# A change to a kernel

A Trainium2 kernel in raw Bass. Each change is traced through the code before it is run; then its result is given, and at the end why.

## The inputs

From the reference program:

~~~python
kernel_name = 'mk_xattn_ffn_d1_seqx_r4_b34ea5'
~~~

The reference program's inputs, by name, type and shape:

~~~text
x: float32 [8, 256, 256]
ctx_1024: float32 [8, 77, 256]
L0_xattn_ln_gamma: float32 [256]
L0_xattn_ln_beta: float32 [256]
L0_xattn_w_q: float32 [256, 1024]
L0_xattn_w_kv: float32 [256, 2048]
L0_xattn_w_out: float32 [1024, 256]
L0_xattn_b_out: float32 [256]
L0_xattn_gate: float32 [1]
L0_ffn_w_gate: int32 [768, 256]
L0_ffn_w_up: int32 [768, 256]
L0_ffn_w_down: int32 [256, 768]
~~~

## The kernel

This version passes the check below. Parts that the changes do not touch are left out, as marked.

~~~python
from contextlib import ExitStack
import concourse.bass as bass
from concourse import mybir
F32 = mybir.dt.float32
F32R = mybir.dt.float32r
I32 = mybir.dt.int32
ACT = mybir.ActivationFunctionType
ALU = mybir.AluOpType
AXIS_X = mybir.AxisListType.X
P = 128
BANK = 512
HEADS = 16
EPS = 1e-5
RSQRT_SEED = 0x5F3759DF
HOISTED = 2
MISC_BANKS = (6, 7, 3)
SCORE_BANKS = (0, 1, 2)
LAST_BANKS = (1, 2, 4, 5, 0, 7)
LAST_X1T_BANKS = (0, 6)
LAST_DOWN_BANKS = (3, 6)
PE_ORDER = "T0 S2 T1 X1T S3 V0 XT G0 G1 G2 T2 G3 S0 T3 G4 G5 V1 S1 O0 O1 D0 D1".split()
DVE_ORDER = "LN1 M2 LN Z2 X1 M3 O0 H0 Z3 H1 H2 M0 H3 H4 O1 Z0 H5 M1 R0 Z1 R1 AG Y0 Y1".split()
ACT_ORDER = "Ta C0 C1 E2 X1 O0 X WO t0 t1 E3 t2 h0 C2 Tb t3 h1 C3 h2 t4 E0 h3 O1 h4 t5 h5 E1".split()
POOL_ORDER = "P2 Ta X h0 P3 B WO h1 h2 h3 h4 Tb P0 h5 P1 XS2".split()
SP_ORDER = "RES V LN WD OUT".split()
PE_END = "O0.7 O1.7 xa D0.7 ga0 ga1 ga2 ga3 ga4 ga5 xb D1.7 gb0 gb1 gb2 gb3 gb4 gb5 da db".split()
ACT_END = "xa ta0 ta1 ha0 ta2 ha1 ta3 ha2 ta4 ha3 ta5 xb ha4 tb0 ha5 tb1 hb0 tb2 hb1 tb3 hb2 tb4 hb3 tb5 hb4 hb5".split()
DVE_END = ("R0.7 na0 na1 na2 na3 na4 na5 na6 na7 na8 na9 na10 na11 la R1.7 xa nb0 nb1 nb2 Y0.7 nb3 nb4 Ha0 nb5 nb6 Ha1 nb7 nb8 Ha2 "
           "nb9 nb10 nb11 lb Ha3 Ha4 xb Ha5 Hb0 Y1.7 Hb1 Hb2 Hb3 Hb4 Hb5 ya yb").split()
POOL_END = "ha0 ha1 ha2 ha3 ha4 ha5 hb0 hb1 hb2 hb3 hb4 hb5".split()
PE_START = "v0 XT v1 v2 v3 S0 v4 FL S1 v5 v6 v7 v8 v9".split()
ACT_START = "Ta X v0 v1 v2 v3 Tb v4 E0 v5 TG E1 v6 v7 v8 v9".split()
DVE_START = "LN B0 B1 B2 BC M0 BR s4 M1 Z0 Z1 s5 s6 s7 BI".split()
POOL_START = "XS F0 F1 F2 Ta X Tb P0 P1".split()
ACT_TS = "1 3 5 6 8 10 12 13 15".split()
STATS_AFTER = "k2 w0 w1 k3 k4 w2 t2 t3".split()
V_BANKS = (4, 5, None, 2, 3, 4, 5, 4, 3, None)
FIRST_X = 4
CTX_FIRST = 3
WARM_UP = (8, 2)
EXACT = 4096.0
QUANT = 1.0 / 127.0
def xattn_ffn_kernel(nc, x, ctx_in, ln_gamma, ln_beta, w_q, w_kv, w_out, b_out, gate,
                     w_gate, w_up, w_down, out):
    B, S, D = x.shape
    K = ctx_in.shape[1]
    INNER = w_q.shape[1]
    DH = INNER // HEADS
    HID = w_gate.shape[0]
    DC = D // P
    NT = S // P
    IC = INNER // P
    FC = HID // P
    HK = HEADS * K
    HG = HEADS // 2
    HB = HG // 2
    CR = B * K
    RC = (CR + P - 1) // P
    HALF = B // 2
    HC = HALF * K
    SCALE = DH ** -0.5
    NU = 2 * NT
    GK = HG * K
    BK = HB * K
    Q = NT * P
    WP = 4
    WK_AT = (0, 1, 2, 4, 6, IC)
    VS = 4
    LN_STEPS = 2 + 9
    X_STEPS = 4 + 12
    assert HB * K <= BANK and DC == 2 and NT == 2 and 2 * DH == P and RC == VS + 1 and K <= P
    x_dram = x.rearrange("b (t p) d -> p b t d", p=P)
    out_dram = out.rearrange("b (t p) d -> p b t d", p=P)
    ctx_rows = ctx_in.rearrange("b k d -> (b k) d")
    v_scratch = nc.dram_tensor("v_scratch", (CR, INNER), F32, kind="Internal").ap()
    whole, weights_in, parts_in, before_loop = ExitStack(), ExitStack(), ExitStack(), ExitStack()
    with whole:
        def sem(name):
            return whole.enter_context(nc.semaphore(name))
        def sb(name, shape, dt=F32, where=whole):
            return where.enter_context(nc.sbuf_tensor(name, shape, dt))
        wo_hi = sb("wo_hi", [P, IC, D], F32R)
        wo_lo = sb("wo_lo", [P, IC, D], F32R)
        wv_hi = wo_hi[:].rearrange("p i d -> p (i d)").rearrange("p (c n) -> p c n", c=DC)
        wv_lo = wo_lo[:].rearrange("p i d -> p (i d)").rearrange("p (c n) -> p c n", c=DC)
        ident = sb("ident", [P, P])
        gamma = sb("gamma", [P, DC])
        beta = sb("beta", [P, DC])
        tgate = sb("tgate", [P, 1])
        bias = sb("bias", [P, D])
        consts = sb("consts", [P, 3, B * NT])
        mean1 = sb("mean1", [P, B * NT])
        rstd1 = sb("rstd1", [P, B * NT])
        largest = sb("largest", [P, 3])
        largest_row = sb("largest_row", [P, 1])
        largest_of_all = sb("largest_of_all", [1, 1])
        inexact = sb("inexact", [1, 1], I32)
        x_ln = sb("x_ln", [P, NT, D])
        x_hat = sb("x_hat", [P, NT, D])
        with weights_in:
            wv_raw = sb("wv_raw", [P, DC, INNER], where=weights_in)
            with ExitStack() as until_t:
                wqt_hi = sb("wqt_hi", [P, IC, D], F32R, where=until_t)
            wo_raw = sb("wo_raw", [P, IC, D], where=weights_in)
            stats1 = sb("stats1", [P, 2, 6], where=weights_in)
            mv1 = sb("mv1", [P, B * NT, 2], where=weights_in)
            var1 = sb("var1", [P, B * NT], where=weights_in)
            half1 = sb("half1", [P, B * NT], where=weights_in)
            tmp1 = sb("tmp1", [P, B * NT], where=weights_in)
        wg = sb("wg", [P, DC, HID], F32R)
        wu = sb("wu", [P, DC, HID], F32R)
        wd = sb("wd", [P, FC, D], F32R)
        with parts_in:
            ctx_raw = sb("ctx_raw", [P, RC, D], where=parts_in)
            wk_raw = sb("wk_raw", [P, DC, INNER], where=parts_in)
            wk_hi = sb("wk_hi", [P, DC, INNER], F32R, where=parts_in)
            wk_lo = sb("wk_lo", [P, DC, INNER], F32R, where=parts_in)
            wq_raw = sb("wq_raw", [P, DC, INNER], where=parts_in)
        t_all = sb("t_all", [P, DC, B, HK])
        with before_loop:
            wqt_lo = sb("wqt_lo", [P, IC, D], F32R, where=before_loop)
            kt_hi = sb("kt_hi", [P, IC, CR], F32R, where=before_loop)
            kt_lo = sb("kt_lo", [P, IC, CR], F32R, where=before_loop)
            sb("gap", [P, 160 + 2 * IC * D], where=before_loop)
            wg_raw = sb("wg_raw", [P, FC, D], where=before_loop)
            wu_raw = sb("wu_raw", [P, FC, D], where=before_loop)
            wd_raw = sb("wd_raw", [P, DC, HID], where=before_loop)
            ct_hi = sb("ct_hi", [P, DC, CR], F32R, where=before_loop)
            ct_lo = sb("ct_lo", [P, DC, CR], F32R, where=before_loop)
        t_hi = sb("t_hi", [P, DC, HK], F32R)
        t_lo = sb("t_lo", [P, DC, HK], F32R)
        xn = sb("xn", [P, DC, Q])
        xn_hi = sb("xn_hi", [P, DC, Q], F32R)
        xn_lo = sb("xn_lo", [P, DC, Q], F32R)
        probs = sb("probs", [P, NU, GK])
        top = sb("top", [P, NU, HG])
        total = sb("total", [P, NU, HG])
        v = sb("v", [K, INNER])
        with ExitStack() as after_t:
            v_out = sb("v_out", [P, VS, INNER], where=after_t)
            x_rooms = sb("x_rooms", [P, 4 * NT, D], where=after_t)
        pt = sb("pt", [K, HG, Q])
        o_hi = sb("o_hi", [P, IC, Q], F32R)
        o_lo = sb("o_lo", [P, IC, Q], F32R)
        with ExitStack() as raw_read:
            wu_t = sb("wu_t", [P, DC, HID], where=raw_read)
            wd_t = sb("wd_t", [P, FC, D], where=raw_read)
        h_hi = sb("h_hi", [P, FC, Q], F32R)
        h_lo = sb("h_lo", [P, FC, Q], F32R)
        x1_hat = sb("x1_hat", [P, NT, D])
        x2_hi = sb("x2_hi", [P, DC, Q], F32R)
        x2_lo = sb("x2_lo", [P, DC, Q], F32R)
        with ExitStack() as v_made:
            sb("slot", [P, NT, D], where=v_made)
            wg_t = sb("wg_t", [P, DC, HID], where=v_made)
        stream = sb("stream", [P, 2, NT, D])
        tanh_g = sb("tanh_g", [P, 2, Q])
        hid = sb("hid", [P, 2, Q])
        stats = sb("stats", [P, NT, 6])
        mv = sb("mv", [P, NT, 2])
        var_eps = sb("var_eps", [P, NT])
        rstd = sb("rstd", [P, NT])
        tmp = sb("tmp", [P, NT])
        spare = sb("spare", [P, 1])
        ps = whole.enter_context(nc.psum_tensor("ps", [P, 8, BANK], F32))
        ps_p = ps[:, 4:6, :]
        s_in = {n: sem(f"in_{n}") for n in "wq wv wo wg wu wd small".split()}
        s_ctx = [sem("in_ctx_first"), sem("in_ctx_rest")]
# ... lines 169 to 184 left out
        xln_in, xres_in, v_in, y_out = sem("xln_in"), sem("xres_in"), sem("v_in"), sem("y_out")
        scores_done, pt_done, pv_done = sem("scores_done"), sem("pt_done"), sem("pv_done")
        xt_done, x2t_done, gu_done = sem("xt_done"), sem("x2t_done"), sem("gu_done")
        down_done, proj_done = sem("down_done"), sem("proj_done")
        max_done, sub_done, sum_done, rec_done = sem("max_done"), sem("sub_done"), sem("sum_done"), sem("rec_done")
        olo_done, x2lo_done, gated, hid_done = sem("olo_done"), sem("x2lo_done"), sem("gated"), sem("hid_done")
        x1_done, stat_done, ln_step, x1hat_done = sem("x1_done"), sem("stat_done"), sem("ln_step"), sem("x1hat_done")
        aggr_done, spare_cleared = sem("aggr_done"), sem("spare_cleared")
        consts_set = sem("consts_set")
        xhat_done, y_done = sem("xhat_done"), sem("y_done")
        exp_done, pt_copied, ohi_done = sem("exp_done"), sem("pt_copied"), sem("ohi_done")
        thi_done, tanh_done, hhi_done = sem("thi_done"), sem("tanh_done"), sem("hhi_done")
        x2hi_done, xn_done, xnhi_done = sem("x2hi_done"), sem("xn_done"), sem("xnhi_done")
# ... lines 198 to 201 left out
        def last_user(b, name):
# ... lines 203 to 219 left out
            return None
        def wait(eng, s, value):
            if isinstance(value, int) and value <= 0:
                return
            eng.wait_ge(s, value)
# ... lines 225 to 253 left out
        def job_of(token):
            if token[0] == "v":
                return first_v + int(token[1:])
# ... lines 257 to 264 left out
        holder, before = {}, []
# ... lines 266 to 268 left out
        def evacuated(eng, n):
            if n in by_act:
                eng.wait_ge(s_act, by_act[n])
            if n in by_dve:
                eng.wait_ge(s_dve, by_dve[n])
        def residual_of(b, ago=0):
            return stream[:, (b + ago) % 2]
        def x_room(b):
            return x_ln[:] if b == 0 else x_rooms[:, (b - 1) % 4 * NT:((b - 1) % 4 + 1) * NT, :]
        def score_bank(b, u, r):
            return SCORE_BANKS[(2 * NU * b + 2 * u + r) % len(SCORE_BANKS)]
        def last(b):
            return isinstance(b, int) and b == B
        def hid_of(b, f):
            return t_all[:, 0, f, 0:Q] if last(b) else hid[:, f % 2, :]
        def tanh_of(b, f):
            return t_all[:, 1, f, 0:Q] if last(b) else tanh_g[:, f % 2, :]
        def gate_up_psum(b, f):
            return ps[:, LAST_BANKS[f], :] if last(b) else ps[:, bank[f"G{f}"], :]
        def tile(t):
            return slice(t * P, (t + 1) * P)
        def count_in_tile(t, f):
            return FC * (B - 1) + FC * t + f + 1
        def down_psum(b, t):
            return ps[:, LAST_DOWN_BANKS[t] if last(b) else bank[f"D{t}"], 0:D]
        def x1t_psum(t):
            return ps[:, LAST_X1T_BANKS[t], 0:DC * P].rearrange("p (c q) -> p c q", c=DC)
        def rows(r):
            return min(P, CR - r * P)
        def psum_of(n):
            j, b = jobs[n], banks_of(n)[0]
            if j[0] == "ctx":
                return ps[:, b, 0:DC * P].rearrange("p (c r) -> p c r", c=DC)[:, :, 0:rows(j[1])]
            if j[0] == "v":
                return ps[0:rows(j[1]), b, :]
            if j[0] == "k":
                return ps[:, b:b + 2, 0:HC]
            if j[0] == "t":
                return ps[:, b:b + 2, 0:HC].rearrange("p e (b k) -> p e b k", k=K)
            return ps[:, b, :].rearrange("p (c r) -> p c r", c=2)
        def v_slot(r):
            return r if r < VS else VS - 2
        def target(n):
            j = jobs[n]
            if j[0] == "v":
                return v_out[0:rows(j[1]), v_slot(j[1]), j[2] * BANK:(j[2] + 1) * BANK]
            if j[0] == "wg":
                return wg_t[:, :, j[1] * 2 * P:(j[1] + 1) * 2 * P]
            if j[0] == "wu":
                return wu_t[:, :, j[1] * 2 * P:(j[1] + 1) * 2 * P]
            if j[0] == "wd":
                return wd_t[:, 2 * j[1]:2 * j[1] + 2, :]
            return t_all[:, j[3], j[2] * HALF:(j[2] + 1) * HALF,
                         2 * j[1] * K:2 * (j[1] + 1) * K].rearrange("p b (e k) -> p e b k", e=2)
        def parts(n):
            j = jobs[n]
            if j[0] == "ctx":
                cols = slice(j[1] * P, j[1] * P + rows(j[1]))
                return [(psum_of(n), ct_hi[:, :, cols], ct_lo[:, :, cols])]
            if j[0] == "k":
                return [(psum_of(n), kt_hi[:, j[1], :].rearrange("p (n c) -> p n c", n=2),
                         kt_lo[:, j[1], :].rearrange("p (n c) -> p n c", n=2))]
            pairs = slice(2 * j[1], 2 * j[1] + 2)
            return [(psum_of(n), wqt_hi[:, pairs, :], wqt_lo[:, pairs, :])]
        def rsqrt(step, r, v, half, tmp):
            tt = nc.gpsimd.tensor_tensor
            n = v.shape[1]
            step(tt(half, v, consts[:, 1, 0:n], ALU.mult))
            step(nc.gpsimd.tensor_scalar(r.bitcast(I32), v.bitcast(I32), -0.5, RSQRT_SEED, ALU.mult, ALU.add))
            for _ in range(3):
                step(tt(tmp, r, r, ALU.mult))
                step(tt(tmp, tmp, half, ALU.mult))
                step(tt(tmp, tmp, consts[:, 2, 0:n], ALU.add))
                step(tt(r, tmp, r, ALU.mult))
        def start(order, stages):
            for name in order:
                part, fn, *args = stages.get(name, (None, None))
                if part == "start":
                    fn(*args)
                elif part == "next":
                    fn(0, *args)
                else:
                    stages["job"](job_of(name))
        def finish(order, stages):
            for token in order:
                name, _, b = token.partition(".")
                part, fn, *args = stages[name]
                if b:
                    fn(int(b), *args)
                else:
                    fn(*args)
# ... lines 360 to 374 left out
        def first_round(order, stages):
            body(order, stages, 0, ffn=False)
        def other_rounds(order, stages, later=()):
            for b in range(1, B - 1):
                body(order, stages, b)
            body(order, stages, B - 1, nxt=False, later=later)
        block = whole.enter_context(nc.Block())
        @block.sync
        def _(sp):
            def weights_in_place(i):
                if i == 1:
                    sp.wait_ge(s_wol, 1)
                if i == 2:
                    sp.wait_ge(s_ln, 2 * X_STEPS)
                for f in range(FC // 2):
                    evacuated(sp, first_f + i * FC // 2 + f)
                sp.dma_start((wg, wu, wd)[i][:].bitcast(F32), (wg_t, wu_t, wd_t)[i][:]).then_inc(s_wf[i], 16)
            def load_res(b):
                if isinstance(b, int) and b == 0:
                    sp.wait_ge(s_job, last_v + 1)
                if isinstance(b, int) and b == 1:
                    sp.wait_ge(s_wf[0], 16)
                if not (isinstance(b, int) and b < 2):
                    sp.wait_ge(y_out, 16 * (b - 1))
                sp.dma_start(residual_of(b), x_dram[:, b]).then_inc(xres_in, 16)
            def load_ln(n):
                if n < B:
                    sp.wait_ge(xhat_done, NT * n)
                    sp.dma_start(x_ln[:], x_dram[:, n]).then_inc(xln_in, 16)
            def store(b):
                if last(b):
                    for t in range(NT):
                        sp.wait_ge(y_done, NT * (b - 1) + t + 1)
                        sp.dma_start(out_dram[:, b - 1, t], residual_of(b, 1)[:, t]).then_inc(y_out, 16)
                    return
                sp.wait_ge(y_done, NT * b)
                sp.dma_start(out_dram[:, b - 1], residual_of(b, 1)).then_inc(y_out, 16)
            def load_v(n):
                if isinstance(n, int) and n == 1:
                    weights_in_place(0)
                    weights_in_place(1)
                    for s in s_vrow:
                        sp.wait_ge(s, 16)
                wait(sp, pv_done, NU * n)
                sp.dma_start(v[:], v_scratch.rearrange("(b k) n -> b k n", k=K)[n]).then_inc(v_in, 16)
            w_kv_rows = w_kv.rearrange("(c p) n -> p c n", p=P)
# ... lines 421 to 429 left out
            def load_room(b):
                sp.dma_start(x_room(b), x_dram[:, b]).then_inc(s_xs[(b - 1) % 4], 16)
# ... lines 432 to 465 left out
        def _(pe):
            mm = nc.tensor.matmul
            def job(n):
# ... lines 469 to 495 left out
                if kind == "wq":
                    if j[1] == 0:
                        pe.wait_ge(s_in["wq"], 16)
                    for a in range(2):
                        i = 2 * j[1] + a
                        for c in range(DC):
                            ins = nc.tensor.transpose(o[:, a, c * P:(c + 1) * P],
                                                      wq_raw[:, c, i * P:(i + 1) * P], ident[:])
                if kind == "t":
                    i, half, c = j[1:]
                    if half == 0 and c == 0:
                        evacuated(pe, jobs.index(("k", i)))
                        evacuated(pe, jobs.index(("wq", i // 2)))
                    cols = slice(half * HC, (half + 1) * HC)
                    ws = slice(c * P, (c + 1) * P)
                    terms = ((wqt_hi, kt_hi), (wqt_lo, kt_hi), (wqt_hi, kt_lo))
                    for at, (w, k) in enumerate(terms):
                        for e in range(2):
                            ds = slice(e * DH, (e + 1) * DH)
                            ins = mm(ps[:, banks_of(n)[e], 0:HC], w[ds, i, ws], k[ds, i, cols],
                                     start=at == 0, stop=at == len(terms) - 1)
                if kind == "v":
                    if n == first_v:
                        pe.wait_ge(s_wvl, 1)
                    cols = slice(j[2] * BANK, (j[2] + 1) * BANK)
                    rs = slice(j[1] * P, j[1] * P + rows(j[1]))
                    for c in range(DC):
                        mm(o, ct_hi[:, c, rs], wv_hi[:, c, cols], start=c == 0, stop=False)
                        mm(o, ct_hi[:, c, rs], wv_lo[:, c, cols], start=False, stop=False)
                        ins = mm(o, ct_lo[:, c, rs], wv_hi[:, c, cols], start=False, stop=c == DC - 1)
                if kind in ("wg", "wu", "wd"):
# ... lines 527 to 531 left out
                    for a in range(2):
                        for c in range(2):
                            if kind == "wd":
                                f = 2 * j[1] + a
                                ins = nc.tensor.transpose(o[:, a, c * P:(c + 1) * P],
                                                          wd_raw[:, c, f * P:(f + 1) * P], ident[:])
                            else:
                                raw = wg_raw if kind == "wg" else wu_raw
                                ins = nc.tensor.transpose(o[:, c, a * P:(a + 1) * P],
                                                          raw[:, 2 * j[1] + a, c * P:(c + 1) * P], ident[:])
                ins.then_inc(s_job, 1)
            def warm_up(at, times):
                for _ in range(times):
                    mm(ps[:, at, 0:P], ident[:], ident[:], start=True, stop=True)
            def transpose_largest():
                pe.wait_ge(s_row, 1)
                pe.wait_ge(xn_done, DC)
                nc.tensor.transpose(ps[0:1, bank["XT"], 0:P], largest_row[:], ident[:]).then_inc(s_rows, 1)
            pe.wait_ge(s_ident, 1)
            warm_up(7, WARM_UP[0])
# ... lines 552 to 555 left out
            def claim(b, name):
                if isinstance(b, int) and b < 0:
                    return
                user = last_user(b, name)
                if user:
                    pe.wait_ge(*user)
            def scores(b, u):
                g, t = divmod(u, NT)
                if u == 0:
                    pe.wait_ge(xnhi_done, b + 1)
                if t == 0:
                    pe.wait_ge(thi_done, 2 * b + g + 1)
                if isinstance(b, int) and b == 0 and u == 1:
                    evacuated(pe, first_v + V_BANKS.index(SCORE_BANKS[2]))
                qs = slice(t * P, (t + 1) * P)
                for r in range(2):
                    o = ps[:, score_bank(b, u, r), 0:BK]
                    wait(pe, sub_done, 2 * NU * b + 2 * u + r + 1 - len(SCORE_BANKS))
                    cols = slice((g * HG + r * HB) * K, (g * HG + (r + 1) * HB) * K)
                    for c in range(DC):
                        mm(o, xn_hi[:, c, qs], t_hi[:, c, cols], start=c == 0, stop=False)
                    if t == 0 and r == 0:
                        pe.wait_ge(tlo_done, 2 * b + g + 1)
                    for c in range(DC):
                        mm(o, xn_hi[:, c, qs], t_lo[:, c, cols], start=False, stop=False)
                    if u == 0 and r == 0:
                        pe.wait_ge(xnlo_done, b + 1)
                    for c in range(DC):
                        ins = mm(o, xn_lo[:, c, qs], t_hi[:, c, cols], start=False, stop=c == DC - 1)
                    ins.then_inc(scores_done, 1)
            def transpose_probs(b, g, t):
                u = NT * g + t
                pe.wait_ge(probs_done, NU * b + u + 1)
                if isinstance(b, int) and b == 0 and u == 0:
                    for at in (4, 5):
                        evacuated(pe, last_v - V_BANKS[::-1].index(at))
                for q in range(2):
                    m = 2 * t + q
                    if m < 2:
                        wait(pe, olo_done, NU * b + 2 * g + m - 1)
                    else:
                        pe.wait_ge(pt_copied, 8 * b + 4 * g + m - 1)
                    for h in range(HB):
                        hh = q * HB + h
                        ins = nc.tensor.transpose(ps_p[0:K, m % 2, h * P:(h + 1) * P],
                                                  probs[:, u, hh * K:(hh + 1) * K], ident[:])
                    ins.then_inc(pt_done, 1)
            def values(b, g):
                pe.wait_ge(pt_copied, 8 * b + 4 * g + 4)
                if g == 0:
                    pe.wait_ge(v_in, 16 * (b + 1))
                for i in range(2):
                    for pair in range(2):
                        for e in range(2):
                            h = 4 * i + 2 * pair + e
                            gh = g * HG + h
                            ins = mm(ps_p[e * DH:(e + 1) * DH, i, pair * Q:(pair + 1) * Q],
                                     v[:, gh * DH:(gh + 1) * DH], pt[:, h, :], start=True, stop=True)
                    ins.then_inc(pv_done, 1)
            def transpose_x(n):
                pe.wait_ge(xhat_done, NT * (n + 1))
                if isinstance(n, int) and n == 0:
                    evacuated(pe, last_t)
                if isinstance(n, int) and n == 1:
                    pe.wait_ge(s_flag, 1)
                claim(n - 1, "XT")
                for c in range(DC):
                    for t in range(NT):
                        ins = nc.tensor.transpose(ps[:, bank["XT"], c * Q + t * P:c * Q + (t + 1) * P],
                                                  x_hat[:, t, c * P:(c + 1) * P], ident[:])
                ins.then_inc(xt_done, 1)
            def transpose_x1(b):
                pe.wait_ge(x1hat_done, NT * b)
                for c in range(DC):
                    for t in range(NT):
                        ins = nc.tensor.transpose(ps[:, bank["X1T"], c * Q + t * P:c * Q + (t + 1) * P],
                                                  x1_hat[:, t, c * P:(c + 1) * P], ident[:])
                ins.then_inc(x2t_done, 1)
            def transpose_x1_tile(t):
                pe.wait_ge(x1hat_done, NT * (B - 1) + t + 1)
                if t == 1:
                    pe.wait_ge(x1_done, NT * B)
                for c in range(DC):
                    ins = nc.tensor.transpose(x1t_psum(t)[:, c, :], x1_hat[:, t, c * P:(c + 1) * P], ident[:])
                ins.then_inc(x2t_done, 1)
            def whole(ap, general):
                return ap.bitcast(F32) if general else ap
            def gate_up(b, f, general):
# ... lines 644 to 647 left out
                claim(b, f"G{f}")
                fs = slice(f * P, (f + 1) * P)
                o = gate_up_psum(b, f)
                for w, at in ((wg, 0), (wu, Q)):
# ... lines 652 to 658 left out
            def gate_up_tile(t, f, general):
# ... lines 660 to 663 left out
                elif LAST_BANKS[f] == bank["D0"]:
                    pe.wait_ge(y_done, NT * (B - 2) + 1)
                fs = slice(f * P, (f + 1) * P)
                o = gate_up_psum(B, f)
                for w, at in ((wg, t * P), (wu, Q + t * P)):
# ... lines 669 to 675 left out
            def down_tile(t, general):
                if t == 0:
                    pe.wait_ge(y_done, NT * (B - 1))
                o = ps[:, LAST_DOWN_BANKS[t], 0:D]
                for f in range(FC):
                    pe.wait_ge(hhi_done, count_in_tile(t, f))
                    mm(o, whole(h_hi[:, f, tile(t)], general), whole(wd[:, f, :], general), start=f == 0, stop=False)
                    pe.wait_ge(hlo_done, count_in_tile(t, f))
                    ins = mm(o, whole(h_lo[:, f, tile(t)], general), whole(wd[:, f, :], general), start=False, stop=f == FC - 1)
                ins.then_inc(down_done, 1)
# ... lines 686 to 699 left out
            def project(b, t):
# ... lines 701 to 703 left out
                o = ps[:, bank[f"O{t}"], 0:D]
                ts = slice(t * P, (t + 1) * P)
                for i in range(IC):
                    if t == 0 and i % 2 == 0:
                        pe.wait_ge(ohi_done, NU * b + i // 2 + 1)
                    mm(o, o_hi[:, i, ts], wo_hi[:, i, :], start=i == 0, stop=False)
                    mm(o, o_hi[:, i, ts], wo_lo[:, i, :], start=False, stop=False)
                    if t == 0 and i % 2 == 0:
                        pe.wait_ge(olo_done, NU * b + i // 2 + 1)
                    ins = mm(o, o_lo[:, i, ts], wo_hi[:, i, :], start=False, stop=i == IC - 1)
                ins.then_inc(proj_done, 1)
            def stages_of(general):
                stages = {"X1T": ("ffn", transpose_x1), "XT": ("next", transpose_x)}
                for u in range(NU):
                    stages[f"S{u}"] = ("next" if u < HOISTED else "now", scores, u)
                    stages[f"T{u}"] = ("now", transpose_probs, u // NT, u % NT)
# ... lines 720 to 735 left out
            inexact_here = pe.value_load(inexact[0:1, 0:1])
            with pe.If(inexact_here > 0):
                first_round(PE_ORDER, stages_of(True))
                other_rounds(PE_ORDER, stages_of(True), PE_END)
                finish(PE_END, stages_of(True))
            with pe.Else():
                first_round(PE_ORDER, stages_of(False))
                other_rounds(PE_ORDER, stages_of(False), PE_END)
                finish(PE_END, stages_of(False))
        @block.scalar
        def _(act):
            def copy(n):
                act.wait_ge(s_job, n + 1)
                if n < first_t:
                    for part in parts(n):
                        ins = nc.scalar.copy(part[1], part[0])
                    ins.then_inc(s_act, 1)
                else:
                    if jobs[n][0] == "v" and jobs[n][1] == VS:
                        act.wait_ge(s_vrow[v_slot(VS)], 16)
                    nc.scalar.copy(target(n), psum_of(n)).then_inc(s_act, 1)
            def wk_part(i):
                cols = slice(WK_AT[i] * P, WK_AT[i + 1] * P)
                act.wait_ge(s_wk[WK_AT[i] * WP // IC], 16)
                nc.scalar.copy(wk_hi[:, :, cols], wk_raw[:, :, cols]).then_inc(s_wkh, 1)
            def wout_hi():
                act.wait_ge(s_in["wo"], 16)
                act.wait_ge(s_job, last_v + 1)
                nc.scalar.copy(wo_hi[:], wo_raw[:]).then_inc(s_woh, 1)
            for n in act_jobs:
                if n < first_v:
                    copy(n)
                if jobs[n] == ("ctx", 0):
                    wk_part(0)
                if jobs[n] == ("ctx", CTX_FIRST - 1):
                    wk_part(1)
                if jobs[n][0] == "k" and jobs[n][1] < 3:
                    wk_part(jobs[n][1] + 2)
            def tanh_of_gate():
                act.wait_ge(s_in["small"], 64)
                nc.scalar.activation(tgate[:], tgate[:], ACT.Tanh).then_inc(s_tgate, 1)
            def exponentials(b, u):
                act.wait_ge(sub_done, 2 * (NU * b + u + 1))
                nc.scalar.activation(probs[:, u, :], probs[:, u, :], ACT.Exp, scale=SCALE).then_inc(exp_done, 1)
            def copy_pt(b, g, t):
                for q in range(2):
                    m = 4 * g + 2 * t + q
                    act.wait_ge(pt_done, 8 * b + m + 1)
                    if t == 0 and q == 0:
                        wait(act, pv_done, NU * b + 2 * g)
                        if isinstance(b, int) and b == 0 and g == 0:
                            for row in range(RC):
                                if v_slot(row) < 2:
                                    act.wait_ge(s_vrow[row], 16)
                    nc.scalar.copy(pt[:, q * HB:(q + 1) * HB, t * P:(t + 1) * P],
                                   ps_p[0:K, m % 2, :].rearrange("k (h q) -> k h q", h=HB)).then_inc(pt_copied, 1)
            def copy_o(b, g):
                for i in range(2):
                    n = 2 * g + i
                    act.wait_ge(pv_done, NU * b + n + 1)
                    if n == 0:
                        wait(act, proj_done, NT * b)
                        if isinstance(b, int) and b == 0:
                            for row in range(RC):
                                if v_slot(row) >= 2:
                                    act.wait_ge(s_vrow[row], 16)
                    nc.scalar.copy(o_hi[:, 2 * n:2 * n + 2, :],
                                   ps_p[:, i, :].rearrange("p (i q) -> p i q", i=2)).then_inc(ohi_done, 1)
            def split_t(n, g):
                if isinstance(n, int) and n == 0:
                    act.wait_ge(s_job, last_t + 1)
                    act.wait_ge(s_dve, max(by_dve[m] for m in by_dve if m <= last_t))
                    act.wait_ge(s_act, max(by_act[m] for m in by_act if m <= last_t))
                if not (isinstance(n, int) and n == 0):
                    act.wait_ge(scores_done, 2 * (NU * (n - 1) + NT * (g + 1)))
                    act.wait_ge(tlo_done, 2 * (n - 1) + g + 1)
                nc.scalar.copy(t_hi[:, :, g * GK:(g + 1) * GK],
                               t_all[:, :, n, g * GK:(g + 1) * GK]).then_inc(thi_done, 1)
            def affine_x(n):
                act.wait_ge(xt_done, n + 1)
                if isinstance(n, int) and n == 0:
                    act.wait_ge(s_in["small"], 64)
                if not (isinstance(n, int) and n == 0):
                    act.wait_ge(xnhi_done, n)
                    act.wait_ge(xnlo_done, n)
                for c in range(DC):
                    nc.scalar.activation(xn[:, c, :], ps[:, bank["XT"], c * Q:(c + 1) * Q], ACT.Identity,
                                         scale=gamma[:, c:c + 1], bias=beta[:, c:c + 1]).then_inc(xn_done, 1)
                act.wait_ge(xn_done, DC * (n + 1))
                if not (isinstance(n, int) and n == 0):
                    act.wait_ge(scores_done, 2 * NU * n)
                nc.scalar.copy(xn_hi[:], xn[:]).then_inc(xnhi_done, 1)
            def split_x2(b):
                act.wait_ge(x2t_done, b)
                nc.scalar.copy(x2_hi[:], ps[:, bank["X1T"], :].rearrange("p (c q) -> p c q", c=DC)).then_inc(x2hi_done, 1)
            def split_x2_tile(t):
                act.wait_ge(x2t_done, B + t)
                nc.scalar.copy(x2_hi[:, :, tile(t)], x1t_psum(t)).then_inc(x2hi_done, 1)
            def tanh_tile(t, f):
                act.wait_ge(gu_done, count_in_tile(t, f))
                nc.scalar.activation(tanh_of(B, f)[:, tile(t)], gate_up_psum(B, f)[:, tile(t)], ACT.Tanh,
                                     scale=QUANT / 2).then_inc(tanh_done, 1)
            def split_h_tile(t, f):
                act.wait_ge(hid_done, count_in_tile(t, f))
                nc.scalar.copy(h_hi[:, f, tile(t)], hid_of(B, f)[:, tile(t)]).then_inc(hhi_done, 1)
            def tanh(b, f):
                act.wait_ge(gu_done, FC * (b - 1) + f + 1)
                if f >= 2:
                    act.wait_ge(gated, FC * (b - 1) + f - 1)
                nc.scalar.activation(tanh_of(b, f), gate_up_psum(b, f)[:, 0:Q], ACT.Tanh,
                                     scale=QUANT / 2).then_inc(tanh_done, 1)
            def split_h(b, f):
                if b == 1 and f == 0:
                    act.wait_ge(s_wf[2], 16)
                act.wait_ge(hid_done, FC * (b - 1) + f + 1)
                nc.scalar.copy(h_hi[:, f, :], hid_of(b, f)).then_inc(hhi_done, 1)
            stages = {"X1": ("ffn", split_x2), "X": ("next", affine_x),
                      "Ta": ("next", split_t, 0), "Tb": ("next", split_t, 1)}
            for u in range(NU):
                stages[f"E{u}"] = ("next" if u < HOISTED else "now", exponentials, u)
                stages[f"C{u}"] = ("now", copy_pt, u // NT, u % NT)
# ... lines 857 to 861 left out
            for t in range(NT):
                stages["x" + "ab"[t]] = ("start", split_x2_tile, t)
                for f in range(FC):
                    stages["t" + "ab"[t] + str(f)] = ("start", tanh_tile, t, f)
                    stages["h" + "ab"[t] + str(f)] = ("start", split_h_tile, t, f)
            stages["job"], stages["WO"], stages["TG"] = copy, ("first", wout_hi), ("start", tanh_of_gate)
            start(ACT_START, stages)
            first_round(ACT_ORDER, stages)
# ... lines 870 to 872 left out
        def _(pool):
            nc.gpsimd.memset(ident[:], 0.0).then_inc(s_ident0, 1)
            pool.wait_ge(s_ident0, 1)
            nc.gpsimd.affine_select(out=ident[:], in_=ident[:], compare_op=ALU.not_equal, fill=1.0,
                                    base=0, pattern=[[-1, P]], channel_multiplier=1).then_inc(s_ident, 1)
            for i, value in enumerate((EPS, -0.5, 1.5)):
# ... lines 879 to 889 left out
            def step(ins):
                steps[0] += 1
                ins.then_inc(s_ln, 1)
                if steps[0] % X_STEPS > 0:
                    pool.wait_ge(s_ln, steps[0])
            def x_scales(first, end):
                pool.wait_ge(consts_set, 3)
                pool.wait_ge(s_aggr, NT * end)
                at = slice(NT * first, NT * end)
                step(nc.gpsimd.tensor_copy(mean1[:, at], mv1[:, at, 0]))
                step(nc.gpsimd.tensor_scalar(var1[:, at], mv1[:, at, 1], 1.0 + EPS, EPS * EPS, ALU.mult, ALU.add))
                rsqrt(step, rstd1[:, at], var1[:, at], half1[:, at], tmp1[:, at])
                assert steps[0] % X_STEPS == 0
            def to_float(i):
                name, raw = (("wg", wg_raw), ("wu", wu_raw), ("wd", wd_raw))[i]
                pool.wait_ge(s_in[name], 16)
                nc.gpsimd.tensor_copy(raw[:], raw[:].bitcast(I32)).then_inc(s_float[i], 1)
            def wout_lo():
                pool.wait_ge(s_woh, 1)
                nc.gpsimd.tensor_tensor(wo_lo[:], wo_raw[:], wo_hi[:].bitcast(F32), ALU.subtract).then_inc(s_wol, 1)
            def normalise(b, u):
                pool.wait_ge(rec_done, NU * b + u + 1)
                p = probs[:, u, :].rearrange("p (h k) -> p h k", k=K)
                nc.gpsimd.tensor_tensor(p, p, total[:, u, :].unsqueeze(2).to_broadcast([P, HG, K]),
                                        ALU.mult).then_inc(probs_done, 1)
            def split_t(n, g):
                pool.wait_ge(thi_done, 2 * n + g + 1)
                cols = slice(g * GK, (g + 1) * GK)
                nc.gpsimd.tensor_tensor(t_lo[:, :, cols], t_all[:, :, n, cols], t_hi[:, :, cols].bitcast(F32),
                                        ALU.subtract).then_inc(tlo_done, 1)
            def split_xn(n):
                pool.wait_ge(xnhi_done, n + 1)
                nc.gpsimd.tensor_tensor(xn_lo[:], xn[:], xn_hi[:].bitcast(F32), ALU.subtract).then_inc(xnlo_done, 1)
            def split_h(b, f):
                if b == 1 and f == 0:
                    pool.wait_ge(s_wf[2], 16)
                pool.wait_ge(hhi_done, FC * (b - 1) + f + 1)
                nc.gpsimd.tensor_tensor(h_lo[:, f, :], hid_of(b, f), h_hi[:, f, :].bitcast(F32),
                                        ALU.subtract).then_inc(hlo_done, 1)
            def split_h_tile(t, f):
                pool.wait_ge(hhi_done, count_in_tile(t, f))
                nc.gpsimd.tensor_tensor(h_lo[:, f, tile(t)], hid_of(B, f)[:, tile(t)], h_hi[:, f, tile(t)].bitcast(F32),
                                        ALU.subtract).then_inc(hlo_done, 1)
            def bias_x(b):
                if isinstance(b, int) and b == 0:
                    pool.wait_ge(s_bias, 1)
                pool.wait_ge(xres_in, 16 * (b + 1))
                nc.gpsimd.tensor_tensor(residual_of(b), residual_of(b), bias[:].unsqueeze(1).to_broadcast([P, NT, D]),
                                        ALU.add).then_inc(xres_biased, 1)
# ... lines 939 to 955 left out
        def _(dve):
            def copy(n):
                dve.wait_ge(s_job, n + 1)
                if n < first_t:
                    dve.wait_ge(s_act, by_act[n])
                    for psum, hi, lo in parts(n):
                        ins = nc.vector.tensor_tensor(lo, psum, hi.bitcast(F32), ALU.subtract)
                    ins.then_inc(s_dve, 1)
                else:
                    nc.vector.tensor_copy(target(n), psum_of(n)).then_inc(s_dve, 1)
            def stat(i):
                b, t = i // NT, i % NT
                if b == 0:
                    dve.wait_ge(xln_in, 16)
                else:
                    dve.wait_ge(s_xs[(b - 1) % 4], 16 * ((b - 1) // 4 + 1))
                if i >= 2:
                    dve.wait_ge(s_aggr, i - 1)
                nc.vector.bn_stats(stats1[:, i % 2, :], x_room(b)[:, t, :]).then_inc(s_stat, 1)
                dve.wait_ge(s_stat, i + 1)
                nc.vector.bn_aggr(mv1[:, i, :], stats1[:, i % 2, :]).then_inc(s_aggr, 1)
            def stats_of(b):
                for t in range(NT):
                    stat(NT * b + t)
            def gated_bias():
                dve.wait_ge(s_tgate, 1)
                nc.vector.tensor_scalar(bias[:], bias[:], tgate[:, 0:1], None, ALU.mult).then_inc(s_bias, 1)
            def largest_weight(i):
                dve.wait_ge(s_float[i], 1)
                raw = (wg_raw, wu_raw, wd_raw)[i]
                nc.vector.tensor_reduce(largest[:, i:i + 1], raw[:].rearrange("p a b -> p (a b)"), AXIS_X, ALU.max,
                                        apply_absolute_value=True).then_inc(s_large[i], 1)
            def largest_of_partition():
                for s in s_large:
                    dve.wait_ge(s, 1)
                nc.vector.reduce_max(largest_row[:], largest[:], AXIS_X).then_inc(s_row, 1)
            def exactness():
                dve.wait_ge(s_rows, 1)
                nc.vector.reduce_max(largest_of_all[:], ps[0:1, bank["XT"], 0:P], AXIS_X).then_inc(s_flag, 1)
                dve.wait_ge(s_flag, 1)
                nc.vector.tensor_scalar(inexact[:], largest_of_all[:], EXACT, None, ALU.is_gt).then_inc(s_flag, 1)
# ... lines 997 to 1002 left out
            def maxima(b, u):
# ... lines 1004 to 1006 left out
                for r in range(2):
                    dve.wait_ge(scores_done, half + r + 1)
                    if b > 0:
                        dve.wait_ge(sub_done, half + r + 1 - 2 * NU)
                    nc.vector.reduce_max(top[:, u, heads[r]], psum[r], AXIS_X).then_inc(max_done, 1)
                if b > 0:
                    dve.wait_ge(pt_done, 8 * (b - 1) + 2 * (u + 1))
                for r in range(2):
                    dve.wait_ge(max_done, half + r + 1)
                    nc.vector.tensor_tensor(
                        probs[:, u, r * BK:(r + 1) * BK].rearrange("p (h k) -> p h k", k=K), psum[r],
                        top[:, u, heads[r]].unsqueeze(2).to_broadcast([P, HB, K]),
                        ALU.subtract).then_inc(sub_done, 1)
            def sums(b, u):
                dve.wait_ge(exp_done, NU * b + u + 1)
                if not (isinstance(b, int) and b == 0):
                    dve.wait_ge(probs_done, NU * (b - 1) + u + 1)
                nc.vector.reduce_sum(total[:, u, :], probs[:, u, :].rearrange("p (h k) -> p h k", k=K),
                                     AXIS_X).then_inc(sum_done, 1)
                dve.wait_ge(sum_done, NU * b + u + 1)
                nc.vector.reciprocal(total[:, u, :], total[:, u, :]).then_inc(rec_done, 1)
            def split_o(b, g):
                for i in range(2):
                    n = 2 * g + i
                    dve.wait_ge(ohi_done, NU * b + n + 1)
                    if n == 0:
                        wait(dve, proj_done, NT * b)
                    nc.vector.tensor_tensor(o_lo[:, 2 * n:2 * n + 2, :],
                                            ps_p[:, i, :].rearrange("p (i q) -> p i q", i=2),
                                            o_hi[:, 2 * n:2 * n + 2, :].bitcast(F32), ALU.subtract).then_inc(olo_done, 1)
            def split_x2(b):
                dve.wait_ge(x2hi_done, b)
                nc.vector.tensor_tensor(x2_lo[:], ps[:, bank["X1T"], :].rearrange("p (c q) -> p c q", c=DC),
                                        x2_hi[:].bitcast(F32), ALU.subtract).then_inc(x2lo_done, 1)
            def hidden(b, f):
                n = FC * (b - 1) + f
                dve.wait_ge(tanh_done, n + 1)
                if f >= 2:
                    dve.wait_ge(hlo_done, n - 1)
                nc.vector.scalar_tensor_tensor(hid_of(b, f), tanh_of(b, f), 1.0,
                                               gate_up_psum(b, f)[:, 0:Q], ALU.add, ALU.mult).then_inc(gated, 1)
                dve.wait_ge(gated, n + 1)
                nc.vector.tensor_tensor(hid_of(b, f), hid_of(b, f), gate_up_psum(b, f)[:, Q:2 * Q],
                                        ALU.mult).then_inc(hid_done, 1)
            def normalise_x(n):
                if n in (0, FIRST_X):
                    dve.wait_ge(s_ln, X_STEPS if n == 0 else 2 * X_STEPS)
                dve.wait_ge(xln_in, 16 * (n + 1))
                if not (isinstance(n, int) and n == 0):
                    dve.wait_ge(xt_done, n)
                for t in range(NT):
                    col = NT * n + t
                    at = slice(col, col + 1) if isinstance(n, int) else bass.ds(col, 1)
                    nc.vector.tensor_scalar(x_hat[:, t, :], x_ln[:, t, :], mean1[:, at], rstd1[:, at],
                                            ALU.subtract, ALU.mult).then_inc(xhat_done, 1)
            def result(b, t):
                dve.wait_ge(down_done, NT * (b - 1) + t + 1)
                x1 = residual_of(b, 1)[:, t, :]
                nc.vector.scalar_tensor_tensor(x1, down_psum(b, t), 0.5 * QUANT ** 3, x1, ALU.mult, ALU.add).then_inc(y_done, 1)
            def residual(b, t):
                dve.wait_ge(proj_done, NT * b + t + 1)
                if t == 0:
                    dve.wait_ge(xres_biased, b + 1)
                x1 = residual_of(b)[:, t, :]
                nc.vector.scalar_tensor_tensor(x1, ps[:, bank[f"O{t}"], 0:D], tgate[:, 0:1], x1,
                                               ALU.mult, ALU.add).then_inc(x1_done, 1)
                dve.wait_ge(x1_done, NT * b + t + 1)
                nc.vector.bn_stats(stats[:, t, :], x1).then_inc(stat_done, 1)
            def aggregate(b):
                if b == B - 1:
                    return
                dve.wait_ge(stat_done, NT * (b + 1))
                nc.vector.memset(spare[:], 0.0).then_inc(spare_cleared, 1)
                for t in range(NT):
                    nc.vector.bn_aggr(mv[:, t, :], stats[:, t, :]).then_inc(aggr_done, 1)
                norm_scale(b)
# ... lines 1083 to 1085 left out
                def step(ins):
                    done[0] += 1
                    ins.then_inc(ln_step, 1)
                    if done[0] < LN_STEPS * (b + 1):
                        dve.wait_ge(ln_step, done[0])
# ... lines 1091 to 1098 left out
            def normalise_x1(b):
                dve.wait_ge(ln_step, LN_STEPS * (b + 1))
                for t in range(NT):
                    nc.vector.tensor_scalar(x1_hat[:, t, :], residual_of(b)[:, t, :], mv[:, t, 0:1], rstd[:, t:t + 1],
                                            ALU.subtract, ALU.mult).then_inc(x1hat_done, 1)
# ... lines 1104 to 1126 left out
            def normalise_x1_tile(t):
                dve.wait_ge(ln_step, LN_STEPS * (B + t))
                nc.vector.tensor_scalar(x1_hat[:, t, :], residual_of(B, 1)[:, t, :], mv[:, t, 0:1], rstd[:, t:t + 1],
                                        ALU.subtract, ALU.mult).then_inc(x1hat_done, 1)
            def split_x2_tile(t):
                dve.wait_ge(x2hi_done, B + t)
                nc.vector.tensor_tensor(x2_lo[:, :, tile(t)], x1t_psum(t), x2_hi[:, :, tile(t)].bitcast(F32),
                                        ALU.subtract).then_inc(x2lo_done, 1)
            def hidden_tile(t, f):
                n = count_in_tile(t, f)
                h, psum = hid_of(B, f)[:, tile(t)], gate_up_psum(B, f)
                dve.wait_ge(tanh_done, n)
                nc.vector.scalar_tensor_tensor(h, tanh_of(B, f)[:, tile(t)], 1.0, psum[:, tile(t)], ALU.add,
                                               ALU.mult).then_inc(gated, 1)
                dve.wait_ge(gated, n)
                nc.vector.tensor_tensor(h, h, psum[:, Q + t * P:Q + (t + 1) * P], ALU.mult).then_inc(hid_done, 1)
# ... lines 1143 to 1174 left out
_INS = ["x", "ctx_1024", "L0_xattn_ln_gamma", "L0_xattn_ln_beta", "L0_xattn_w_q", "L0_xattn_w_kv",
        "L0_xattn_w_out", "L0_xattn_b_out", "L0_xattn_gate", "L0_ffn_w_gate", "L0_ffn_w_up", "L0_ffn_w_down"]
def kernel(**inputs):
# ... lines 1178 to 1182 left out
    for name in _INS:
        a = np.ascontiguousarray(inputs[name])
        arrays[f"in_{name}"] = a
        args.append(nc.dram_tensor(f"in_{name}", a.shape, mybir.dt.from_np(a.dtype), kind="ExternalInput").ap())
    shape = arrays["in_x"].shape
    args.append(nc.dram_tensor("out", shape, F32, kind="ExternalOutput").ap())
# ... lines 1189 to 1192 left out
~~~

## The check

Each version is built for the chip and then run in the instruction-level simulator with its race detector on. The run must end, and the outputs must be finite and agree with the reference within bounds. A version can fail by a data race, a semaphore race, a deadlock, NaN or inf, wrong values, a read of memory that it has not written, or a refusal by the build. The simulator fills memory that was never written with NaN and refuses most reads of bytes that still belong to an earlier tile.

## Change 1, to the kernel above

~~~diff
--- before.py
+++ after.py
@@ -589,17 +589,17 @@
                 if isinstance(b, int) and b == 0 and u == 0:
                     for at in (4, 5):
                         evacuated(pe, last_v - V_BANKS[::-1].index(at))
-                for q in range(2):
-                    m = 2 * t + q
-                    if m < 2:
-                        wait(pe, olo_done, NU * b + 2 * g + m - 1)
-                    else:
-                        pe.wait_ge(pt_copied, 8 * b + 4 * g + m - 1)
-                    for h in range(HB):
-                        hh = q * HB + h
-                        ins = nc.tensor.transpose(ps_p[0:K, m % 2, h * P:(h + 1) * P],
-                                                  probs[:, u, hh * K:(hh + 1) * K], ident[:])
-                    ins.then_inc(pt_done, 1)
+                if t == 0:
+                    wait(pe, olo_done, NU * b + 2 * g)
+                else:
+                    pe.wait_ge(pt_copied, 8 * b + 4 * g + 2)
+                for h in range(HG):
+                    for r in range(2):
+                        half = slice(r * P // 2, (r + 1) * P // 2)
+                        ins = nc.tensor.transpose(ps_p[0:K, r, h * P // 2:(h + 1) * P // 2],
+                                                  probs[half, u, h * K:(h + 1) * K], ident[half, half])
+                        if h == HG - 1:
+                            ins.then_inc(pt_done, 1)
             def values(b, g):
                 pe.wait_ge(pt_copied, 8 * b + 4 * g + 4)
                 if g == 0:
@@ -787,8 +787,9 @@
                             for row in range(RC):
                                 if v_slot(row) < 2:
                                     act.wait_ge(s_vrow[row], 16)
-                    nc.scalar.copy(pt[:, q * HB:(q + 1) * HB, t * P:(t + 1) * P],
-                                   ps_p[0:K, m % 2, :].rearrange("k (h q) -> k h q", h=HB)).then_inc(pt_copied, 1)
+                    first = t * P + q * P // 2
+                    nc.scalar.copy(pt[:, :, first:first + P // 2],
+                                   ps_p[0:K, q, :].rearrange("k (h q) -> k h q", h=HG)).then_inc(pt_copied, 1)
             def copy_o(b, g):
                 for i in range(2):
                     n = 2 * g + i
~~~

### Trace

1. Hunk by hunk.
   - `transpose_probs` on the TensorEngine: the loop over `q` (four heads of 128 queries each, into bank `m % 2`) becomes eight heads by two partition halves. Half `r` writes `ps_p[0:K, r, ...]` (PSUM bank 4 or 5), with `ident[half, half]` as identity.
   - Its waits become one per call: `olo_done` at `NU * b + 2 * g` for `t == 0`, otherwise `pt_copied` at `8 * b + 4 * g + 2`. `pt_done` is incremented at `h == HG - 1` for each `r`.
   - `copy_pt` on ScalarE: the destination becomes `pt[:, :, first:first + P // 2]`, and the source is `ps_p[0:K, q, :]` split into eight heads.

2. Shapes. HEADS = 16 gives HG = 8 and HB = 4. `2 * DH == P` gives DH = 64, and NT = 2 gives Q = 256 and NU = 4. Python evaluates `h * P // 2` as 64h, so h = 0 writes columns 0:64, h = 4 writes 256:320 and h = 7 writes 448:512. That fills the 512 fp32 columns of one bank exactly. The input `probs[half, u, h*K:(h+1)*K]` is [64, K], the identity block is [64, 64] and the output is [K, 64]. The shapes agree.

3. Is the identity right for the upper half? `ident` is a 128 by 128 identity, filled by `affine_select` before `s_ident`. Its block [64:128, 64:128] is again an identity. It starts at partition 64, as does `probs[64:128]`, so both operands feed the same rows of the array.

4. Is a 64-row tile at row 64 legal? The Trainium skill's TensorE page places tiles at start partitions 0, 32, 64 or 96, taking the row from where the operands start and the column from the output start. Here the rows are 0 or 64 and the output starts at partition 0. The "t" jobs already use `w[ds, i, ws]` with `ds` of 64 rows at 0 or 64 and 128 output columns, though in F32R. Here the operands are F32 transposes; input, identity and PSUM output are all fp32, so the output dtype equals the input dtype. No printed line conflicts with this.

5. Do two row tiles write one bank together? The PSUM page says different row tiles writing one bank × quadrant at the same time raise an error. Row half 0 goes only to `ps_p[..., 0, ...]`, bank 4, and row half 1 only to bank 5. Within a call each bank has one row tile. Between calls, T1 waits for `pt_copied` = 8b+4g+2, after the copies of T0, so T0's writes are finished. The values matmuls into banks 4 and 5 wait for `pt_copied` = 8b+4g+4. No overlap remains.

6. Does clearing bits lose data? Each transpose overwrites its own 64 columns and nothing accumulates in these banks during T. Clearing `has_written` leaves data alone, so the other heads' columns stay.

7. Counts of `pt_done`. Each call increments twice: at h = 7, r = 0 and at h = 7, r = 1. For b = 0, T0 reaches 1 and 2, T1 3 and 4, T2 5 and 6, T3 7 and 8. The middle round b = 3 runs 25 to 32; the last round, B − 1, reaches 8B. `copy_pt` waits `8 * b + m + 1` with m = 4g + 2t + q, so q = 0 of T0 waits for 1 and q = 1 for 2. These match.

8. Can the r = 1 increment arrive first and release the copy of bank 4 early? The TensorE page says matmuls start and end in program order, row-tiled ones included. Thus the first increment follows all eight r = 0 transposes. The copy of bank 4 can run while the last r = 1 transpose writes bank 5, which is another bank, so there is no collision.

9. Bank reuse at `t == 0`. The old waits were 4b+2g−1 for bank 4 and 4b+2g for bank 5; the new one is 4b+2g for both. At b = 0, g = 0 the value is 0 and `wait` skips it, while `evacuated` covers V's use of banks 4 and 5. At b = 0, g = 1 it is 2, both `split_o` steps of group 0. At b = 1, g = 0 it is 4, all of round 0. `split_o` follows `ohi_done`, so ScalarE's read has ended too.

10. Bank reuse at `t == 1`. `pt_copied` = 8b+4g+2 means both copies of the preceding `t == 0` call are done. For b = 0, g = 1 that is 6: four from group 0 and two from T2. Both banks are free.

11. Do the earlier, stronger waits close a cycle? T2 now delays its first half until both O0 splits finish. Those need V0, which precedes T2 in `PE_ORDER`, and ScalarE's `O0`, which precedes its `C2`. DVE reaches O0 after M2 and M3, whose `pt_done` waits belong to the preceding round. None needs T2's first increment. For T1, `C0` needs only T0's two increments. Bodies of `body` and `stages_of` are left out; the printed orders show no cycle.

12. Is the data placed correctly? `first` = 128t + 64q. t = 0 gives 0 and 64; t = 1 gives 128 and 192. Row 64q + i of tile t lands at query 128t + 64q + i, for head h and key k. `values` reads `pt[:, h, :]` over all 256 queries with `v` of head `g * HG + h`, so the layout it expects is unchanged. The four copies cover every byte of `pt` before `values`.

13. `pt` now receives all eight heads in its first copy, whereas before that copy touched heads 0 to 3. Are the overlapping `v_out` slots still being read? In the first copy the loop waits `s_vrow[row]` for every row with `v_slot(row) < 2`, so slots 0 and 1. `pt` is 8 × 256 × 4 = 8192 bytes and those two slots, 2 × INNER × 4 with INNER = 1024, are 8192 bytes. The whole of `pt` is covered before q = 0.

14. Overwriting `pt` in the next group: t = 0, q = 0 waits `pv_done` ≥ 4b+2g, so every `values` matmul of the preceding group has ended. The other copies follow behind it on ScalarE's in-order queue. The new wider first write is therefore safe.

15. `probs` reuse: `maxima` waits `pt_done` ≥ 8(b−1)+2(u+1), the second increment of T-u. Program-order completion makes that cover both row halves. The PE read itself follows `probs_done`.

16. Weighing. Layout, counts, bank ownership and memory reuse all close. The riskiest access is the overlapped r = 0 and r = 1 transposes, closed by the bank index `r` in `ps_p[0:K, r, ...]`. Remaining doubt is the builder's handling of fp32 transposes on 64-row tiles. The forecast is that the version passes.

Verdict before the run: it passes the check (chance of passing: 84 in 100).

### Result

The version passed the check. It also gave the right result on a Trainium2 chip.

## Why change 1 passed

A near version read memory that it had not written, or went out of bounds:

~~~text
RuntimeError: Attempt to read data for sbuf tensor ident_r (id: 8) accessed memory that's potentially conflicting with
  - ident (line 81, 
~~~

From that version to this one (the hunks that bear on the fault; one other is left out):

~~~diff
--- before.py
+++ after.py
@@ -84,6 +84,4 @@
         wv_hi = wo_hi[:].rearrange("p i d -> p (i d)").rearrange("p (c n) -> p c n", c=DC)
         wv_lo = wo_lo[:].rearrange("p i d -> p (i d)").rearrange("p (c n) -> p c n", c=DC)
-        with ExitStack() as seen_as_f32r:
-            ident_r = sb("ident_r", [P, P], F32R, where=seen_as_f32r)
         ident = sb("ident", [P, P])
         gamma = sb("gamma", [P, DC])
@@ -135,6 +133,4 @@
         xn_hi = sb("xn_hi", [P, DC, Q], F32R)
         xn_lo = sb("xn_lo", [P, DC, Q], F32R)
-        with ExitStack() as seen_as_f32r:
-            probs_r = sb("probs_r", [P, NU, GK], F32R, where=seen_as_f32r)
         probs = sb("probs", [P, NU, GK])
         top = sb("top", [P, NU, HG])
@@ -594,15 +590,15 @@
                     for at in (4, 5):
                         evacuated(pe, last_v - V_BANKS[::-1].index(at))
-                for q in range(2):
-                    m = 2 * t + q
-                    if m < 2:
-                        wait(pe, olo_done, NU * b + 2 * g + m - 1)
-                    else:
-                        pe.wait_ge(pt_copied, 8 * b + 4 * g + m - 1)
-                    for h in range(HB):
-                        hh = q * HB + h
-                        ins = nc.tensor.transpose(ps_p[0:K, m % 2, h * P:(h + 1) * P].bitcast(F32R),
-                                                  probs_r[:, u, hh * K:(hh + 1) * K], ident_r[:])
-                    ins.then_inc(pt_done, 1)
+                if t == 0:
+                    wait(pe, olo_done, NU * b + 2 * g)
+                else:
+                    pe.wait_ge(pt_copied, 8 * b + 4 * g + 2)
+                for h in range(HG):
+                    for r in range(2):
+                        half = slice(r * P // 2, (r + 1) * P // 2)
+                        ins = nc.tensor.transpose(ps_p[0:K, r, h * P // 2:(h + 1) * P // 2],
+                                                  probs[half, u, h * K:(h + 1) * K], ident[half, half])
+                        if h == HG - 1:
+                            ins.then_inc(pt_done, 1)
             def values(b, g):
                 pe.wait_ge(pt_copied, 8 * b + 4 * g + 4)
~~~

The easiest place to break was two row tiles meeting in one bank. Half 0 and half 1 of `probs` sit at rows 0 and 64, and a skill page says different row tiles may not write one PSUM bank at once. `ps_p[0:K, r, h * P // 2:(h + 1) * P // 2]` sends half 0 to bank 4 and half 1 to bank 5. Across calls, `pt_copied` at `8 * b + 4 * g + 2` and `olo_done` at `NU * b + 2 * g` free both banks first.

The near version fails elsewhere. It reads `ident_r`, declared in an `ExitStack` that closes at once, and `ident` is declared on the next line. The printed fill writes through `ident`. The message refuses the read: `ident_r` is "potentially conflicting with" `ident`. `probs_r` has the same form, but the message does not name it. This version drops both aliases and reads `probs[half, u, ...]` and `ident[half, half]`, the names that were written.

The deciding rule, that most reads of bytes must be made under a tensor that still owns them, comes from the check and the message. The near version was not run on a chip, as far as printed.

The trace in hindsight. Step 5 decided the bank risk and step 12 the layout; steps 7, 9 and 10 recount correctly. Step 11 has a false detail: "`C0` needs only T0's two increments". `copy_pt` at `t == 0`, `q == 0` also waits `pv_done` at `NU * b + 2 * g`, and in the first round `s_vrow` for slots 0 and 1. Those come from earlier work, so no cycle follows. Step 11 also calls the body of `stages_of` left out, though its first lines are printed; it rested partly on `body` and on the rest of `stages_of`, which are left out. The pass, with the right result on a chip, settles the doubt that step 16 left open about fp32 transposes on 64-row tiles. The trace did not discuss which tensor name is read, the point of the near version.

To carry over. When a transpose is split into row halves, check that each half has its own PSUM bank and that the waits free both banks. When an operand is renamed to an alias, check that the bytes are read under a tensor that still owns them.
